# A change to a kernel

A Trainium2 kernel in Tile for eight cores. Each change is traced through the code before it is run; then its result is given, and at the end why.

## The inputs

From the reference program:

~~~python
kernel_name = 'mk_flamingo_gated_d2_seqx_r4_02be8a'
~~~

The reference program's inputs, by name, type and shape, before any split over the cores:

~~~text
x: bfloat16 [4, 512, 256]
ctx_1024: bfloat16 [4, 64, 256]
g_xattn: bfloat16 [2]
g_ffn: bfloat16 [2]
L0_xattn_Wq: bfloat16 [256, 256]
L0_xattn_Wk: bfloat16 [256, 256]
L0_xattn_Wv: bfloat16 [256, 256]
L0_xattn_Wo: bfloat16 [256, 256]
L0_ffn_gate_w: bfloat16 [8, 256]
L0_ffn_W1: bfloat16 [8, 256, 1024]
L0_ffn_b1: bfloat16 [8, 1024]
L0_ffn_W2: bfloat16 [8, 1024, 256]
L0_ffn_b2: bfloat16 [8, 256]
L0_ffn_sW1: bfloat16 [256, 1024]
L0_ffn_sb1: bfloat16 [1024]
L0_ffn_sW2: bfloat16 [1024, 256]
L0_ffn_sb2: bfloat16 [256]
L1_xattn_Wq: bfloat16 [256, 256]
L1_xattn_bq: bfloat16 [256]
L1_xattn_Wk: bfloat16 [256, 256]
L1_xattn_bk: bfloat16 [256]
L1_xattn_Wv: bfloat16 [256, 256]
L1_xattn_bv: bfloat16 [256]
L1_xattn_ln_gamma: bfloat16 [256]
L1_xattn_ln_beta: bfloat16 [256]
L1_ffn_Wr: bfloat16 [256, 8]
L1_ffn_W1: bfloat16 [8, 256, 1024]
L1_ffn_b1: bfloat16 [8, 1024]
L1_ffn_W2: bfloat16 [8, 1024, 256]
L1_ffn_b2: bfloat16 [8, 256]
~~~

## The kernel

This version passes the check below. Parts that the changes do not touch are left out, as marked.

~~~python
import concourse.bass as bass
import concourse.tile as tile
from concourse import mybir
from concourse.replica_groups import get_cc_xor_peer_info
F32 = mybir.dt.float32
BF = mybir.dt.bfloat16
U32 = mybir.dt.uint32
ALU = mybir.AluOpType
ACT = mybir.ActivationFunctionType
AX = mybir.AxisListType
I32 = mybir.dt.int32
PE, AC = mybir.EngineType.PE, mybir.EngineType.Activation
NE = 8
NB = 11
NS = 8
EPS = 1e-5
WARM0 = 16
def input_shard_spec():
    return {
        "x": (("core_a", "core_b"), "hbm", None),
        "ctx_1024": (("core_a", "core_b"), None, None),
    }
def kernel(tc, ins, outs):
# ... lines 24 to 26 left out
    with ExitStack() as st:
        cp = st.enter_context(tc.sbuf_pool(name="const", bufs=1))
        wk = st.enter_context(tc.sbuf_pool(name="work", bufs=2))
        hp = st.enter_context(tc.sbuf_pool(name="hid", bufs=3))
        ps = st.enter_context(tc.psum_pool(name="ps", bufs=1))
        def pst(shape, dt, tag, bufs):
            return ps.tile(shape, dt, name=tag, tag=tag, bufs=bufs)
        ones = cp.tile([128, 256], BF, name="ones")
        nc.vector.memset(ones[:], 1.0)
        def keep_warm(n):
            p = pst([128, 256], F32, "Y", 2)
            for _ in range(n):
                nc.tensor.matmul(p[:], lhsT=ones[:, 0:128], rhs=ones[:], start=True, stop=True)
        keep_warm(WARM0)
        ident = cp.tile([128, 128], BF, name="ident")
# ... lines 42 to 44 left out
        gt = cp.tile([128, 4], BF, name="gt")
        nc.gpsimd.dma_start(out=gt[:, 0:2], in_=ins["g_xattn"][None, :].to_broadcast([128, 2]))
        x_bf = cp.tile([128, 2, 256], BF, name="x_bf")
        ctx_sb = cp.tile([64, 256], BF, name="ctx_sb")
        def loadw(nm, eng):
            t = cp.tile([128, 2, 256], BF, name=nm, tag="wnat", bufs=4)
            eng.dma_start(out=t[:], in_=ins[nm].rearrange("(k p) d -> p k d", p=128))
            return t
# ... lines 53 to 58 left out
        sW = cp.tile([128, 8, 512], BF, name="sW", tag="t8")
# ... lines 60 to 64 left out
        rowsB = cp.tile([128, 128], BF, name="rowsB")
# ... lines 66 to 69 left out
        b1 = [cp.tile([8, 1024], BF, name=f"b1_{l}") for l in range(2)]
        b2 = [cp.tile([9, 256], BF, name=f"b2_{l}") for l in range(2)]
        wall = {}
        def loadall(l, u):
            wall[l, u] = t = cp.tile([128, 8, 2048], BF, name=f"wall_{l}_{u}")
            if u == 1:
                nc.sync.dma_start(out=t[:].rearrange("p e (k f) -> p (e k) f", k=2),
                                  in_=ins[f"L{l}_ffn_W1"].rearrange("e (k p) f -> p (e k) f", p=128))
            else:
                nc.sync.dma_start(out=t[:].rearrange("p e (c d) -> p (e c) d", c=8),
                                  in_=ins[f"L{l}_ffn_W2"].rearrange("e (c p) d -> p (e c) d", p=128))
# ... lines 81 to 89 left out
        bkb = cp.tile([64, 256], BF, name="bkb")
        nc.sync.dma_start(out=bkb[:], in_=ins["L1_xattn_bk"][None, :].to_broadcast([64, 256]))
        bvb = cp.tile([64, 256], BF, name="bvb")
        nc.sync.dma_start(out=bvb[:], in_=ins["L1_xattn_bv"][None, :].to_broadcast([64, 256]))
        gam = cp.tile([128, 256], BF, name="gam")
        nc.sync.dma_start(out=gam[:], in_=ins["L1_xattn_ln_gamma"][None, :].to_broadcast([128, 256]))
        bet = cp.tile([128, 256], BF, name="bet")
        nc.sync.dma_start(out=bet[:], in_=ins["L1_xattn_ln_beta"][None, :].to_broadcast([128, 256]))
        wr = cp.tile([128, 2, 8], BF, name="wr")
# ... lines 99 to 104 left out
        iota8 = cp.tile([128, 8], F32, name="iota8")
        nc.gpsimd.iota(iota8[:], pattern=[[1, 8]], base=0, channel_multiplier=0, allow_small_or_imprecise_dtypes=True)
        iotaP = cp.tile([128, 1], F32, name="iotaP")
        nc.gpsimd.iota(iotaP[:], pattern=[[0, 1]], base=0, channel_multiplier=1, allow_small_or_imprecise_dtypes=True)
        mhalf = cp.tile([128, 2], F32, name="mhalf")
        nc.gpsimd.memset(mhalf[:], -0.5)
        bm16 = cp.tile([128, 8, 16], F32, name="bm16")
        nc.gpsimd.memset(bm16[:], 1.0)
        nc.gpsimd.affine_select(out=bm16[:], in_=bm16[:], pattern=[[-16, 8], [0, 16]], compare_op=ALU.is_ge,
                                fill=0.0, base=0, channel_multiplier=1)
        nc.gpsimd.affine_select(out=bm16[:], in_=bm16[:], pattern=[[16, 8], [0, 16]], compare_op=ALU.is_ge,
                                fill=0.0, base=15, channel_multiplier=-1)
        iota128 = cp.tile([128, 128], BF, name="iota128")
        nc.gpsimd.iota(iota128[:], pattern=[[1, 128]], base=0, channel_multiplier=0, allow_small_or_imprecise_dtypes=True)
        iotaN = cp.tile([128, NB], F32, name="iotaN")
        nc.gpsimd.iota(iotaN[:], pattern=[[-128, NB]], base=2048, channel_multiplier=0, allow_small_or_imprecise_dtypes=True)
        iotaB = cp.tile([128, NB], F32, name="iotaB")
        nc.gpsimd.iota(iotaB[:], pattern=[[1, NB]], base=0, channel_multiplier=0, allow_small_or_imprecise_dtypes=True)
        upper = cp.tile([128, 128], BF, name="upper")
        nc.gpsimd.memset(upper[:], 1.0)
        nc.gpsimd.affine_select(out=upper[:], in_=upper[:], pattern=[[1, 128]], compare_op=ALU.is_gt,
                                fill=0.0, base=0, channel_multiplier=-1)
        DV = mybir.EngineType.DVE
        ordered = tc.manual_schedule(engines={PE, AC, DV})
        ordered.__enter__()
        warm = cp.tile([128, 1], F32, name="warm")
        nc.scalar.activation(warm[:], ones[:, 0:1], ACT.Gelu)
        tg = cp.tile([128, 4], F32, name="tg")
        tgh = cp.tile([128, 1], F32, name="tgh")
        def copy(eng, dst, src):
            (nc.vector.tensor_copy if eng == "v" else nc.scalar.copy)(dst, src)
        def transp(dst, src_list, eng, rows=128):
            n = len(src_list)
            p = pst([128, n, 128], BF, "tp", 2)
            for i, s in enumerate(src_list):
                nc.tensor.transpose(p[:, i, 0:rows], s, ident[0:rows, 0:rows])
            copy(eng, dst, p[:, :, 0:rows])
        def rstd(mv, nm):
            rs = cp.tile([128, 2], F32, name=f"rs_{nm}")
            ve = wk.tile([128, 2], F32, name="ve", tag="ve")
            nc.vector.tensor_scalar(ve[:], mv[:, :, 1], EPS, None, op0=ALU.add)
            nc.gpsimd.tensor_tensor(rs[:], ve[:], mhalf[:], op=ALU.pow)
            return rs
        def ln_stats(srcs, nm):
            mv = wk.tile([128, 2, 2], F32, name="mv", tag="mv")
            st6 = wk.tile([128, 2, 6], F32, name="bst", tag="bst")
            for i in range(2):
                nc.vector.bn_stats(st6[:, i, :], srcs[i])
            for i in range(2):
                nc.vector.bn_aggr(mv[:, i, :], st6[:, i, :])
            return mv, rstd(mv, nm)
        ctxT = cp.tile([128, 2, 64], BF, name="ctxT")
        transp(ctxT[:], [ctx_sb[:, 0:128], ctx_sb[:, 128:256]], "v", rows=64)
        def wT(w, e0, e1):
            t = cp.tile([128, 2, 256], BF, name="wT", tag="wT", bufs=3)
            for k in range(2):
                transp(t[:, k, :].rearrange("p (j o) -> p j o", j=2),
                       [w[:, j, 128 * k:128 * k + 128] for j in range(2)], e0 if k == 0 else e1)
            return t
        at16 = cp.tile([128, 8192], BF, name="at16", tag="t16")
        def proj(wt, tag):
            p = pst([128, 2, 64], F32, tag, 2)
            for j in range(2):
                for k in range(2):
                    nc.tensor.matmul(p[:, j, :], lhsT=wt[:, k, 128 * j:128 * j + 128], rhs=ctxT[:, k, :],
                                     start=(k == 0), stop=(k == 1))
            return p
        kbd, vbd = (at16[:, o:o + 1024].rearrange("p (j h s) -> p j h s", j=2, h=8) for o in (0, 1024))
        KW = at16[:, 2048:4096].rearrange("p (k j f) -> p k j f", k=2, j=2)
        VW = at16[:, 4096:6144].rearrange("p (q d) -> p q d", q=8)
        wk0T = wT(wk0, "v", "s")
        pk = proj(wk0T, "Y")
        mv, rs = ln_stats([x_bf[:, i, :] for i in range(2)], "a0")
# ... lines 178 to 182 left out
        vT = cp.tile([128, 2, 64], F32, name="vT")
# ... lines 184 to 187 left out
        xnk = cp.tile([128, 2, 256], BF, name="xn", tag="xn", bufs=2)
        xnT = cp.tile([128, 2, 256], BF, name="xnT", tag="xnT", bufs=2)
        for i in range(2):
            nc.vector.tensor_scalar(xnk[:, i, :], x_bf[:, i, :], mv[:, i, 0:1], rs[:, i:i + 1],
                                    op0=ALU.subtract, op1=ALU.mult)
        def make_KW(j):
            for k in range(2):
                p = pst([128, 512], F32, "A", 2)
                nc.tensor.matmul(p[:], lhsT=wq0[:, j, 128 * k:128 * k + 128], rhs=kbd[:, j].rearrange("p h s -> p (h s)"),
                                 start=True, stop=True)
                copy("v" if k == 0 else "s", KW[:, k, j, :], p[:])
# ... lines 199 to 204 left out
        vsum = cp.tile([128, 2], F32, name="vsum")
        nc.vector.tensor_reduce(vsum[:], vT[:], axis=AX.X, op=ALU.add)
        vsb = cp.tile([128, 2, 128], BF, name="vsb")
        nc.vector.tensor_copy(vsb[:], vsum[:, :, None].to_broadcast([128, 2, 128]))
        nc.vector.tensor_scalar(tgh[:], tg[:, 0:1], 0.5, None, op0=ALU.mult)
        sgT = cp.tile([128, 8, 256], BF, name="sgT", tag="h4")
        def scores(q):
            p = pst([128, 2, 256], F32, "A", 2)
            for u in range(2):
                pr = 2 * q + u
                j, hh = pr // 4, pr % 4
                for k in range(2):
                    nc.tensor.matmul(p[:, u, :], lhsT=KW[:, k, j, 128 * hh:128 * hh + 128], rhs=xnT[:, k, :],
                                     start=(k == 0), stop=(k == 1))
            nc.scalar.activation(sgT[:, 2 * q:2 * q + 2, :], p[:], ACT.Tanh, scale=0.125)
        def values(q):
            p = pst([128, 2, 256], F32, "Y", 2)
            for u in range(2):
                pr = 2 * q + u
                j, hh = pr // 4, pr % 4
                nc.tensor.matmul(p[:, u, :], lhsT=vbd[:, j].rearrange("p h s -> p (h s)")[:, 128 * hh:128 * hh + 128],
                                 rhs=wo0T[:, j, :], start=True, stop=True)
            nc.vector.tensor_scalar(VW[:, 2 * q:2 * q + 2, :], p[:], tgh[:], None, op0=ALU.mult)
        x1 = cp.tile([128, 2, 256], F32, name="x1", tag="xres", bufs=2)
        ao = [pst([128, 256], F32, "acc", 2) for i in range(2)]
        def attend(q):
            for pr in (2 * q, 2 * q + 1):
                for i in range(2):
                    nc.tensor.matmul(ao[i][:], lhsT=sgT[:, pr, 128 * i:128 * i + 128], rhs=VW[:, pr, :],
                                     start=(pr == 0), stop=(pr == 7))
# ... lines 235 to 246 left out
        xc = cp.tile([128, 2, 256], F32, name="xc", tag="xres", bufs=2)
# ... lines 248 to 250 left out
        bTs = cp.tile([128, 128], F32, name="bTs")
        gateT = cp.tile([128, 2, 8], BF, name="gateT")
        transp(bTs[:, None, :], [rowsB[:]], "s")
        nc.gpsimd.tensor_copy(gateT[:], bTs[:, 10:26].rearrange("p (k e) -> p k e", k=2))
        bqT = cp.tile([128, 2], BF, name="bqT")
# ... lines 256 to 259 left out
        keep_warm(8)
        def x_make0(i):
            nc.vector.tensor_tensor(x1[:, i, :], xc[:, i, :], ao[i][:], op=ALU.add)
        M1 = cp.tile([128, 2, 256], BF, name="M1")
        bqB = cp.tile([128, 256], F32, name="bqB")
        gamt = cp.tile([128, 256], F32, name="gamt")
        x1b = cp.tile([128, 2, 256], F32, name="x1b")
        def l1_context():
            wts = []
            for nm, w in (("wk1T", wk1), ("wv1T", wv1)):
                t = cp.tile([128, 2, 256], BF, name="wT", tag="wT", bufs=3)
                for k in range(2):
                    transp(t[:, k, :].rearrange("p (j o) -> p j o", j=2),
                           [w[:, j, 128 * k:128 * k + 128] for j in range(2)], "v")
                    yield
                wts.append(t)
            kv1 = []
            for nm, wt, bb in (("k1", wts[0], bkb), ("v1", wts[1], bvb)):
                p = pst([64, 256], F32, "tp", 2)
                for k in range(2):
                    nc.tensor.matmul(p[:], lhsT=ctxT[:, k, :], rhs=wt[:, k, :], start=(k == 0), stop=(k == 1))
                t = cp.tile([64, 256], BF, name=nm)
                nc.vector.tensor_tensor(t[:], p[:], bb[:], op=ALU.add)
                kv1.append(t)
                yield
            yield
            kvp = pst([128, 2, 128], F32, "tp", 2)
            for j in range(2):
                nc.tensor.matmul(kvp[:, j, :], lhsT=kv1[0][:, 128 * j:128 * j + 128], rhs=kv1[1][:, 128 * j:128 * j + 128],
                                 start=True, stop=True)
            kvbd = cp.tile([128, 2, 128], BF, name="kvbd")
            for j in range(2):
                nc.vector.scalar_tensor_tensor(kvbd[:, j, :], kvp[:, j, :], 0.25, bm16[:].rearrange("p a b -> p (a b)"),
                                               op0=ALU.mult, op1=ALU.mult)
            yield
            yield
            for k in range(2):
                mp = pst([128, 256], F32, "tp", 2)
                for j in range(2):
                    nc.tensor.matmul(mp[:, 128 * j:128 * j + 128], lhsT=wq1[:, j, 128 * k:128 * k + 128],
                                     rhs=kvbd[:, j, :], start=True, stop=True)
                nc.vector.tensor_copy(M1[:, k, :], mp[:])
                nc.vector.tensor_tensor(M1[:, k, 128 * k:128 * k + 128], mp[:, 128 * k:128 * k + 128], ident[:], op=ALU.add)
                yield
            yield
            cs = pst([128, 256], F32, "tp", 2)
            for k in range(2):
                nc.tensor.matmul(cs[:], lhsT=ones[:, 0:128], rhs=M1[:, k, :], start=(k == 0), stop=(k == 1))
            for k in range(2):
                nc.vector.scalar_tensor_tensor(M1[:, k, :], cs[:], -1.0 / 256, M1[:, k, :], op0=ALU.mult, op1=ALU.add)
            yield
            bqp = pst([128, 2, 128], F32, "tp", 2)
            for j in range(2):
                nc.tensor.matmul(bqp[:, j, :], lhsT=bqT[:, j:j + 1].to_broadcast([128, 128]), rhs=kvbd[:, j, :],
                                 start=True, stop=True)
            nc.vector.tensor_copy(bqB[:], bqp[:].rearrange("p a b -> p (a b)"))
            nc.gpsimd.tensor_scalar(gamt[:], gam[:], tg[:, 1:2], None, op0=ALU.mult)
            bett = cp.tile([128, 256], F32, name="bett")
            nc.gpsimd.tensor_scalar(bett[:], bet[:], tg[:, 1:2], None, op0=ALU.mult)
            for i in range(2):
                nc.gpsimd.tensor_tensor(x1b[:, i, :], x1[:, i, :], bett[:], op=ALU.add)
            yield
        hS = cp.tile([128, 8, 256], BF, name="hS", tag="h4")
        def moe(l, x_in, lag, x_make=None, extra=iter(())):
            xn = cp.tile([128, 2, 256], BF, name="xn", tag="xn", bufs=2)
            xT = cp.tile([128, 2, 256], BF, name="xnT", tag="xnT", bufs=2)
            mv = wk.tile([128, 2, 2], F32, name="mv", tag="mv")
            for i in range(2):
                if x_make is not None:
                    x_make(i)
                st6 = wk.tile([128, 6], F32, name="bst", tag="bst")
                nc.vector.bn_stats(st6[:], x_in[:, i, :])
                nc.vector.bn_aggr(mv[:, i, :], st6[:])
                nc.vector.tensor_scalar(xn[:, i, :], x_in[:, i, :], mv[:, i, 0:1], None, op0=ALU.subtract)
                transp(xT[:, :, 128 * i:128 * i + 128], [xn[:, i, 0:128], xn[:, i, 128:256]], "s")
            rs = rstd(mv, f"f{l}")
            rw = gateT if l == 0 else wr
            nb = 9 if l == 0 else 8
            def ct(shape, nm, dt=F32):
                return cp.tile(shape, dt, name=f"{nm}{l}")
            hAll = cp.tile([128, NS, 8, 128], BF, name="hAll", tag="t16")
            acc = [pst([128, 256], F32, "acc", 2) for i in range(2)]
            def adv(g, n=1):
                for _ in range(n):
                    next(g, None)
            def shared():
                xs = cp.tile([128, 2, 256], BF, name="xs", tag="xnT", bufs=2)
                for i in range(2):
                    dg = wk.tile([128, 128], BF, name="dg", tag="dg")
                    nc.scalar.activation(dg[:], ident[:], ACT.Copy, scale=rs[:, i:i + 1])
                    p = pst([128, 2, 128], F32, "Y", 2)
                    for k in range(2):
                        nc.tensor.matmul(p[:, k, :], lhsT=xn[:, i, 128 * k:128 * k + 128], rhs=dg[:], start=True, stop=True)
                    nc.scalar.copy(xs[:, :, 128 * i:128 * i + 128], p[:])
                yield
                for c2 in range(4):
                    p = pst([128, 2, 256], F32, "Y", 2)
                    for u in range(2):
                        c = 2 * c2 + u
                        for k in range(2):
                            nc.tensor.matmul(p[:, u, :], lhsT=sW1[:, k, 128 * c:128 * c + 128], rhs=xs[:, k, :],
                                             start=(k == 0), stop=(k == 1))
                    for u in range(2):
                        c = 2 * c2 + u
                        nc.scalar.activation(hS[:, c, :], p[:, u, :], ACT.Gelu, bias=bTs[:, c:c + 1])
                    yield
                for c in range(8):
                    for i in range(2):
                        nc.tensor.matmul(acc[i][:], lhsT=hS[:, c, 128 * i:128 * i + 128], rhs=sW2[:, c, :],
                                         start=(c == 0), stop=False)
                    yield
            gs = shared() if l == 0 else iter(())
            lp = pst([128, 2, 8], F32, "tp", 2)
            for i in range(2):
                for k in range(2):
                    nc.tensor.matmul(lp[:, i, :], lhsT=xT[:, k, 128 * i:128 * i + 128], rhs=rw[:, k, :],
                                     start=(k == 0), stop=(k == 1))
            keep_warm(4 if l == 0 else 6)
            mx = ct([128, 2, 8], "mx")
            mi = ct([128, 2, 8], "mi", U32)
            for i in range(2):
                nc.vector.max(mx[:, i, :], lp[:, i, :])
# ... lines 382 to 395 left out
            nc.gpsimd.tensor_tensor(dd[:], mx[:, :, 0:1], mx[:, :, 1:2], op=ALU.subtract)
            nc.gpsimd.tensor_tensor(dd[:, :, 0], dd[:, :, 0], rs[:], op=ALU.mult)
            th = ct([128, 2, 1], "th")
            nc.scalar.activation(th[:], dd[:], ACT.Tanh, scale=0.5)
            ww = ct([128, 2, 2], "ww")
            nc.gpsimd.tensor_scalar(ww[:, :, 0:1], th[:], 0.5, 0.5, op0=ALU.mult, op1=ALU.add)
            nc.gpsimd.tensor_scalar(ww[:, :, 1:2], th[:], -0.5, 0.5, op0=ALU.mult, op1=ALU.add)
            hi = ct([128, 8], "hi")
            nc.vector.tensor_scalar(hi[:], pp[:, 2, :], 128.5, None, op0=ALU.is_gt)
            nbe = ct([128, 8], "nbe")
            nc.vector.scalar_tensor_tensor(nbe[:], pp[:, 2, :], 0.5, hi[:], op0=ALU.is_gt, op1=ALU.add)
            bs9 = ct([128, 9], "bs9")
            nc.gpsimd.memset(bs9[:, 0:1], 0.0)
            nc.vector.tensor_tensor_scan(bs9[:, 1:9], nbe[:], nbe[:], 0.0, op0=ALU.add, op1=ALU.bypass)
            key = ct([128, 2, 8], "key")
            nc.vector.scalar_tensor_tensor(key[:], bs9[:, None, 0:8].to_broadcast([128, 2, 8]), 128.0, pp[:, 0:2, :],
                                           op0=ALU.mult, op1=ALU.add)
            ge = ct([128, NB, 7], "ge")
            nc.vector.tensor_tensor(ge[:], bs9[:, None, 1:8].to_broadcast([128, NB, 7]),
                                    iotaB[:, :, None].to_broadcast([128, NB, 7]), op=ALU.is_le)
            jk = ct([128, 2, 2, 8], "jk")
            nc.vector.tensor_tensor(jk[:], m[:], key[:, :, None, :].to_broadcast([128, 2, 2, 8]), op=ALU.mult)
            eidx = ct([128, NB + 1], "eidx", I32)
            with nc.allow_low_precision("small integer counts"):
                nc.vector.tensor_reduce(eidx[:, 0:NB], ge[:], axis=AX.X, op=ALU.add)
            kk = ct([128, 2, 2], "kk")
            nc.vector.tensor_reduce(kk[:], jk[:], axis=AX.X, op=ALU.add)
            nc.gpsimd.tensor_copy(eidx[:, NB:NB + 1], bs9[:, 8:9])
            oh = ct([8, NB], "oh", BF)
            nc.gpsimd.tensor_scalar(oh[:], eidx[0:8, 0:NB], iotaP[0:8, 0:1], None, op0=ALU.is_equal)
            d = ct([128, 2, 2, NB], "d", I32)
            nc.vector.tensor_tensor(d[:], iotaN[:, None, None, :].to_broadcast([128, 2, 2, NB]),
                                    kk[:, :, :, None].to_broadcast([128, 2, 2, NB]), op=ALU.add)
            nc.vector.tensor_scalar(d[:], d[:], 2047, None, op0=ALU.bitwise_and)
            col = ct([128, 2, NB], "col")
            nc.vector.tensor_tensor(col[:], d[:, :, 0, :], d[:, :, 1, :], op=ALU.min)
            wb = ct([128, 2, 2, NB], "wb")
            nc.gpsimd.tensor_scalar(wb[:], d[:], 127.5, None, op0=ALU.is_lt)
            nc.gpsimd.tensor_tensor(wb[:], wb[:], ww[:, :, :, None].to_broadcast([128, 2, 2, NB]), op=ALU.mult)
            cw = ct([128, 2, NB], "cw")
            nc.gpsimd.tensor_tensor(cw[:], wb[:, :, 0, :], wb[:, :, 1, :], op=ALU.add)
            comb = cp.tile([128, 2, 9], BF, name=f"comb{l}")
            nc.gpsimd.memset(comb[:], 1.0)
            mw = ct([128, 2, 2, 8], "mw")
            nc.gpsimd.tensor_tensor(mw[:], m[:], ww[:, :, :, None].to_broadcast([128, 2, 2, 8]), op=ALU.mult)
            nc.gpsimd.tensor_tensor(comb[:, :, 0:8], mw[:, :, 0, :], mw[:, :, 1, :], op=ALU.add)
            w1f = wall[l, 1][:].rearrange("p e f -> p (e f)")
            w2f = wall[l, 2][:].rearrange("p e f -> p (e f)")
            if l == 0:
                adv(gs, 2)
            else:
                keep_warm(8)
            def load_experts(lo, hi, eng):
                return nc.values_load_multi_w_load_instructions(
                    eidx[0:1, lo:hi], engines=[eng], min_val=0, max_val=7,
                    skip_runtime_bounds_check_because="it counts 7 comparisons, so it is in 0..7")[1]
            ev_pe = load_experts(0, NS, PE)
            nblk = nc.values_load_multi_w_load_instructions(
                eidx[0:1, NB:NB + 1], min_val=0, max_val=NB,
                skip_runtime_bounds_check_because="512 assignments fill at most 11 blocks")[1][0]
            cT = cp.tile([9, 2, 128], BF, name=f"cT{l}")
            def bias_rows():
                cTp = pst([9, 2, 128], BF, "tp", 2)
                for i in range(2):
                    nc.tensor.transpose(cTp[0:nb, i, :], comb[:, i, 0:nb], ident[:])
                nc.vector.tensor_copy(cT[0:nb], cTp[0:nb])
                yield
                for i in range(2):
                    nc.tensor.matmul(acc[i][:], lhsT=cT[0:nb, i, :], rhs=b2[l][0:nb, :], start=(l == 1), stop=False)
                yield
            gb = bias_rows()
            bb = ct([128, 8, NB], "bb")
            def w1_steps(b, epe, hb):
                S = wk.tile([128, 2, 128], BF, name="S", tag="S", bufs=3)
                for i in range(2):
                    nc.vector.tensor_scalar(S[:, i, :], iota128[:], col[:, i, b:b + 1], rs[:, i:i + 1],
                                            op0=ALU.is_equal, op1=ALU.mult)
                yield
                xg = pst([128, 2, 128], F32, "tp", 2)
                for h in range(2):
                    for i in range(2):
                        nc.tensor.matmul(xg[:, h, :], lhsT=xn[:, i, 128 * h:128 * h + 128], rhs=S[:, i, :],
                                         start=(i == 0), stop=(i == 1))
                xgT = wk.tile([128, 2, 128], BF, name="xgT", tag="xgT", bufs=3)
                nc.vector.tensor_copy(xgT[:], xg[:])
                yield
                for c4 in range(2):
                    p = pst([128, 4, 128], F32, "A", 2)
                    for u in range(4):
                        c = 4 * c4 + u
                        for k in range(2):
                            nc.tensor.matmul(p[:, u, :], lhsT=w1f[:, bass.ds(epe * 2048 + (1024 * k + 128 * c), 128)],
                                             rhs=xgT[:, k, :], start=(k == 0), stop=(k == 1))
                        if u == 3:
                            for c in range(4 * c4, 4 * c4 + 4):
                                nc.scalar.activation(hb[:, c, :], p[:, c - 4 * c4, :], ACT.Gelu, bias=bb[:, c, b:b + 1])
                        yield
            def w2_steps(b, epe, hb, stop):
                Sw = wk.tile([128, 2, 128], BF, name="Sw", tag="Sw", bufs=2)
                for i in range(2):
                    nc.vector.tensor_scalar(Sw[:, i, :], iota128[:], col[:, i, b:b + 1], cw[:, i, b:b + 1],
                                            op0=ALU.is_equal, op1=ALU.mult)
                yield
                y = pst([128, 256], F32, "Y", 2)
                for c in range(8):
                    nc.tensor.matmul(y[:], lhsT=hb[:, c, :], rhs=w2f[:, bass.ds(epe * 2048 + 256 * c, 256)],
                                     start=(c == 0), stop=(c == 7))
                    if c == 2:
                        STp = pst([128, 2, 128], BF, "tp", 2)
                        for i in range(2):
                            nc.tensor.transpose(STp[:, i, :], Sw[:, i, :], ident[:])
                        ST = wk.tile([128, 2, 128], BF, name="ST", tag="ST", bufs=2)
                        nc.vector.tensor_copy(ST[:], STp[:])
                    yield
                ysb = wk.tile([128, 256], BF, name="ysb", tag="ysb", bufs=2)
                nc.vector.tensor_copy(ysb[:], y[:])
                yield
                for i in range(2):
                    nc.tensor.matmul(acc[i][:], lhsT=ST[:, i, :], rhs=ysb[:], start=False, stop=stop)
                yield
            g1 = [w1_steps(b, ev_pe[b], hAll[:, b]) for b in range(NS)]
            g2 = [w2_steps(b, ev_pe[b], hAll[:, b], b == NS - 1) for b in range(NS)]
            adv(g1[0], 2)
            bbp = pst([128, 8, NB], F32, "tp", 2)
            for c in range(8):
                nc.tensor.matmul(bbp[:, c, :], lhsT=b1[l][:, 128 * c:128 * c + 128], rhs=oh[:], start=True, stop=True)
            nc.scalar.copy(bb[:], bbp[:])
            adv(g1[1])
            for t in range(NS + lag + 1):
                b2i = t - lag
                if b2i == 0:
                    adv(g2[0])
                for c in range(8):
                    if t < NS:
                        adv(g1[t])
                        adv(gs)
                    if c == 3 and t + 1 < NS:
                        adv(g1[t + 1])
                    if 0 <= b2i < NS:
                        adv(g2[b2i])
                    if c == 5 and t + 2 < NS:
                        adv(g1[t + 2])
                    if c == 5 and 0 <= b2i + 1 < NS and b2i >= 0:
                        adv(g2[b2i + 1])
                    if c == 4 and 0 <= b2i - 1 < NS:
                        adv(g2[b2i - 1])
                    if b2i >= 1 and c % 2 == 1:
                        adv(extra)
                if 0 <= b2i < NS:
                    adv(g2[b2i])
                if t < 2:
                    adv(gb)
            adv(extra, 100)
            with tc.If(nblk > NS):
                e_pe = load_experts(NS, NB, PE)
                for b in range(NS, NB):
                    for _ in w1_steps(b, e_pe[b - NS], hAll[:, b - NS]):
                        pass
                    for _ in w2_steps(b, e_pe[b - NS], hAll[:, b - NS], b == NB - 1):
                        pass
            return acc
        acc = moe(0, x1, lag=4, x_make=x_make0, extra=l1_context())
        every = cp.tile([128, 8, 512], BF, name="every", tag="t8")
        nc.gpsimd.memset(every[:], 0.0)
        x2h = cp.tile([128, 2, 256], BF, name="x2h", tag="xn", bufs=2)
        x2t = cp.tile([128, 2, 256], F32, name="x2t")
        x2b = cp.tile([128, 2, 256], F32, name="x2b", tag="xres", bufs=2)
        xT1 = cp.tile([128, 2, 256], BF, name="xnT", tag="xnT", bufs=2)
        pa = pst([128, 2, 256], F32, "A", 2)
        chain = tc.manual_schedule(engines={mybir.EngineType.Pool})
        chain.__enter__()
        for i in range(2):
            nc.vector.scalar_tensor_tensor(x2h[:, i, :], acc[i][:], tg[:, 2:3], x1[:, i, :], op0=ALU.mult, op1=ALU.add)
        for i in range(2):
            transp(xT1[:, :, 128 * i:128 * i + 128], [x2h[:, i, 0:128], x2h[:, i, 128:256]], "s")
        for i in range(2):
            for k in range(2):
                nc.tensor.matmul(pa[:, i, :], lhsT=xT1[:, k, 128 * i:128 * i + 128], rhs=M1[:, k, :],
                                 start=(k == 0), stop=(k == 1))
        keep_warm(30)
        mv, rs1 = ln_stats([x2h[:, i, :] for i in range(2)], "a1")
        for i in range(2):
            nc.scalar.activation(x2t[:, i, :], acc[i][:], ACT.Copy, scale=tg[:, 2:3])
            nc.gpsimd.tensor_tensor(x2b[:, i, :], x2t[:, i, :], x1b[:, i, :], op=ALU.add)
        w = [wk.tile([128, 256], F32, name="w", tag="w") for i in range(2)]
        for i in range(2):
            nc.vector.scalar_tensor_tensor(w[i][:], pa[:, i, :], rs1[:, i:i + 1], bqB[:], op0=ALU.mult, op1=ALU.add)
        mv, rs2 = ln_stats([w[i][:] for i in range(2)], "b1")
        x3 = cp.tile([128, 2, 256], F32, name="x3", tag="xres", bufs=2)
        for i in range(2):
            nc.vector.scalar_tensor_tensor(w[i][:], w[i][:], mv[:, i, 0:1], gamt[:], op0=ALU.subtract, op1=ALU.mult)
        def x_make1(i):
            nc.vector.scalar_tensor_tensor(x3[:, i, :], w[i][:], rs2[:, i:i + 1], x2b[:, i, :], op0=ALU.mult, op1=ALU.add)
        chain.__exit__(None, None, None)
        acc = moe(1, x3, lag=2, x_make=x_make1)
        mine = cp.tile([128, 2, 256], BF, name="mine", tag="xnT", bufs=2)
# ... lines 592 to 606 left out
        ov = out.rearrange("b (h i p) d -> p (b h) i d", h=2, p=128)
        nc.sync.dma_start(out=ov[:, 0], in_=mine[:])
        for q, (lo, hi) in enumerate(((1, 3), (3, 5), (5, 8))):
# ... lines 610 to 612 left out
~~~

## The check

Each version is built for the chip and then run in the instruction-level simulator with its race detector on. The run must end, and the outputs must be finite and agree with the reference within bounds. A version can fail by a data race, a semaphore race, a deadlock, NaN or inf, wrong values, a read of memory that it has not written, or a refusal by the build. The simulator fills memory that was never written with NaN and refuses most reads of bytes that still belong to an earlier tile. Tile gives a tile its slot at its first write; tiles of one tag take their slots in the order in which the code first writes them, while other ready work may be reordered; a deadlock over slots is found when the kernel is built. The race detector takes semaphore waits and drains, with what follows from them, as order. Queue order serves between TensorE's matmuls and transposes, except in the row-tile case below; on another engine it does not order a compute instruction's write after an earlier compute instruction's read, whatever the distance. It also counts as data races, when nothing orders them, two engines on one PSUM bank and 32-partition quadrant, reads included; two matmuls from different row tiles of one tiling mode into one bank and quadrant; and two Pool instructions in which different Q7 cores both read or both write the same 16 partitions, the cores being counted from each operand's start partition. A wait on an engine's compute instruction covers its earlier compute instructions. Most reads of SBUF or PSUM bytes last written under another tensor's name are refused, padding included.

## Change 1, to the kernel above

~~~diff
--- before.py
+++ after.py
@@ -11,8 +11,8 @@
 I32 = mybir.dt.int32
 PE, AC = mybir.EngineType.PE, mybir.EngineType.Activation
 NE = 8
-NB = 11
-NS = 8
+RING = 4
+MINC = 40
 EPS = 1e-5
 WARM0 = 16
 def input_shard_spec():
@@ -114,12 +114,8 @@
                                 fill=0.0, base=0, channel_multiplier=1)
         nc.gpsimd.affine_select(out=bm16[:], in_=bm16[:], pattern=[[16, 8], [0, 16]], compare_op=ALU.is_ge,
                                 fill=0.0, base=15, channel_multiplier=-1)
-        iota128 = cp.tile([128, 128], BF, name="iota128")
-        nc.gpsimd.iota(iota128[:], pattern=[[1, 128]], base=0, channel_multiplier=0, allow_small_or_imprecise_dtypes=True)
-        iotaN = cp.tile([128, NB], F32, name="iotaN")
-        nc.gpsimd.iota(iotaN[:], pattern=[[-128, NB]], base=2048, channel_multiplier=0, allow_small_or_imprecise_dtypes=True)
-        iotaB = cp.tile([128, NB], F32, name="iotaB")
-        nc.gpsimd.iota(iotaB[:], pattern=[[1, NB]], base=0, channel_multiplier=0, allow_small_or_imprecise_dtypes=True)
+        iota1 = cp.tile([128, 256], BF, name="iota1")
+        nc.gpsimd.iota(iota1[:], pattern=[[1, 256]], base=1, channel_multiplier=0, allow_small_or_imprecise_dtypes=True)
         upper = cp.tile([128, 128], BF, name="upper")
         nc.gpsimd.memset(upper[:], 1.0)
         nc.gpsimd.affine_select(out=upper[:], in_=upper[:], pattern=[[1, 128]], compare_op=ALU.is_gt,
@@ -314,7 +310,7 @@
                                  start=True, stop=True)
             nc.vector.tensor_copy(bqB[:], bqp[:].rearrange("p a b -> p (a b)"))
             nc.gpsimd.tensor_scalar(gamt[:], gam[:], tg[:, 1:2], None, op0=ALU.mult)
-            bett = cp.tile([128, 256], F32, name="bett")
+            bett = cp.tile([128, 256], F32, name="bett", tag="wnat", bufs=4)
             nc.gpsimd.tensor_scalar(bett[:], bet[:], tg[:, 1:2], None, op0=ALU.mult)
             for i in range(2):
                 nc.gpsimd.tensor_tensor(x1b[:, i, :], x1[:, i, :], bett[:], op=ALU.add)
@@ -337,7 +333,7 @@
             nb = 9 if l == 0 else 8
             def ct(shape, nm, dt=F32):
                 return cp.tile(shape, dt, name=f"{nm}{l}")
-            hAll = cp.tile([128, NS, 8, 128], BF, name="hAll", tag="t16")
+            hAll = cp.tile([128, RING, 8, 256], BF, name="hAll", tag="t16")
             acc = [pst([128, 256], F32, "acc", 2) for i in range(2)]
             def adv(g, n=1):
                 for _ in range(n):
@@ -347,13 +343,13 @@
                 for i in range(2):
                     dg = wk.tile([128, 128], BF, name="dg", tag="dg")
                     nc.scalar.activation(dg[:], ident[:], ACT.Copy, scale=rs[:, i:i + 1])
-                    p = pst([128, 2, 128], F32, "Y", 2)
+                    p = pst([128, 2, 128], F32, "A", 2)
                     for k in range(2):
                         nc.tensor.matmul(p[:, k, :], lhsT=xn[:, i, 128 * k:128 * k + 128], rhs=dg[:], start=True, stop=True)
                     nc.scalar.copy(xs[:, :, 128 * i:128 * i + 128], p[:])
                 yield
                 for c2 in range(4):
-                    p = pst([128, 2, 256], F32, "Y", 2)
+                    p = pst([128, 2, 256], F32, "A", 2)
                     for u in range(2):
                         c = 2 * c2 + u
                         for k in range(2):
@@ -369,6 +365,11 @@
                                          start=(c == 0), stop=False)
                     yield
             gs = shared() if l == 0 else iter(())
+            bb = ct([128, 8, 8], "bb")
+            bbp = pst([128, 8, 8], F32, "Y", 2)
+            for c in range(8):
+                nc.tensor.matmul(bbp[:, c, :], lhsT=b1[l][:, 128 * c:128 * c + 128], rhs=ident[0:8, 0:8], start=True, stop=True)
+            nc.scalar.copy(bb[:], bbp[:])
             lp = pst([128, 2, 8], F32, "tp", 2)
             for i in range(2):
                 for k in range(2):
@@ -400,40 +401,15 @@
             ww = ct([128, 2, 2], "ww")
             nc.gpsimd.tensor_scalar(ww[:, :, 0:1], th[:], 0.5, 0.5, op0=ALU.mult, op1=ALU.add)
             nc.gpsimd.tensor_scalar(ww[:, :, 1:2], th[:], -0.5, 0.5, op0=ALU.mult, op1=ALU.add)
-            hi = ct([128, 8], "hi")
-            nc.vector.tensor_scalar(hi[:], pp[:, 2, :], 128.5, None, op0=ALU.is_gt)
-            nbe = ct([128, 8], "nbe")
-            nc.vector.scalar_tensor_tensor(nbe[:], pp[:, 2, :], 0.5, hi[:], op0=ALU.is_gt, op1=ALU.add)
-            bs9 = ct([128, 9], "bs9")
-            nc.gpsimd.memset(bs9[:, 0:1], 0.0)
-            nc.vector.tensor_tensor_scan(bs9[:, 1:9], nbe[:], nbe[:], 0.0, op0=ALU.add, op1=ALU.bypass)
-            key = ct([128, 2, 8], "key")
-            nc.vector.scalar_tensor_tensor(key[:], bs9[:, None, 0:8].to_broadcast([128, 2, 8]), 128.0, pp[:, 0:2, :],
-                                           op0=ALU.mult, op1=ALU.add)
-            ge = ct([128, NB, 7], "ge")
-            nc.vector.tensor_tensor(ge[:], bs9[:, None, 1:8].to_broadcast([128, NB, 7]),
-                                    iotaB[:, :, None].to_broadcast([128, NB, 7]), op=ALU.is_le)
-            jk = ct([128, 2, 2, 8], "jk")
-            nc.vector.tensor_tensor(jk[:], m[:], key[:, :, None, :].to_broadcast([128, 2, 2, 8]), op=ALU.mult)
-            eidx = ct([128, NB + 1], "eidx", I32)
-            with nc.allow_low_precision("small integer counts"):
-                nc.vector.tensor_reduce(eidx[:, 0:NB], ge[:], axis=AX.X, op=ALU.add)
-            kk = ct([128, 2, 2], "kk")
-            nc.vector.tensor_reduce(kk[:], jk[:], axis=AX.X, op=ALU.add)
-            nc.gpsimd.tensor_copy(eidx[:, NB:NB + 1], bs9[:, 8:9])
-            oh = ct([8, NB], "oh", BF)
-            nc.gpsimd.tensor_scalar(oh[:], eidx[0:8, 0:NB], iotaP[0:8, 0:1], None, op0=ALU.is_equal)
-            d = ct([128, 2, 2, NB], "d", I32)
-            nc.vector.tensor_tensor(d[:], iotaN[:, None, None, :].to_broadcast([128, 2, 2, NB]),
-                                    kk[:, :, :, None].to_broadcast([128, 2, 2, NB]), op=ALU.add)
-            nc.vector.tensor_scalar(d[:], d[:], 2047, None, op0=ALU.bitwise_and)
-            col = ct([128, 2, NB], "col")
-            nc.vector.tensor_tensor(col[:], d[:, :, 0, :], d[:, :, 1, :], op=ALU.min)
-            wb = ct([128, 2, 2, NB], "wb")
-            nc.gpsimd.tensor_scalar(wb[:], d[:], 127.5, None, op0=ALU.is_lt)
-            nc.gpsimd.tensor_tensor(wb[:], wb[:], ww[:, :, :, None].to_broadcast([128, 2, 2, NB]), op=ALU.mult)
-            cw = ct([128, 2, NB], "cw")
-            nc.gpsimd.tensor_tensor(cw[:], wb[:, :, 0, :], wb[:, :, 1, :], op=ALU.add)
+            pos1 = ct([128, 2, 8], "pos1")
+            nc.vector.scalar_tensor_tensor(pos1[:], pp[:, 0:2, :], 1.0, msum[:], op0=ALU.add, op1=ALU.mult)
+            cnt = ct([128, 8], "cnt")
+            cols = ct([128, 8], "cols", I32)
+            nc.vector.tensor_scalar(cols[:], pp[:, 2, :], float(MINC), None, op0=ALU.max)
+            nc.vector.tensor_copy(cnt[:], pp[:, 2, :])
+            off9 = ct([128, 9], "off9")
+            nc.gpsimd.memset(off9[:, 0:1], 0.0)
+            offi = ct([128, 8], "offi", I32)
             comb = cp.tile([128, 2, 9], BF, name=f"comb{l}")
             nc.gpsimd.memset(comb[:], 1.0)
             mw = ct([128, 2, 2, 8], "mw")
@@ -441,18 +417,35 @@
             nc.gpsimd.tensor_tensor(comb[:, :, 0:8], mw[:, :, 0, :], mw[:, :, 1, :], op=ALU.add)
             w1f = wall[l, 1][:].rearrange("p e f -> p (e f)")
             w2f = wall[l, 2][:].rearrange("p e f -> p (e f)")
+            ys = [pst([128, 2, 256], F32, "Y", 2) for _ in range(2)]
+            for h in range(4):
+                nc.tensor.matmul(ys[h // 2][:, h % 2, :], lhsT=ones[:, 0:128], rhs=ones[:], start=True, stop=True)
             if l == 0:
                 adv(gs, 2)
-            else:
-                keep_warm(8)
-            def load_experts(lo, hi, eng):
+            def load(src, engines, lo, hi):
                 return nc.values_load_multi_w_load_instructions(
-                    eidx[0:1, lo:hi], engines=[eng], min_val=0, max_val=7,
-                    skip_runtime_bounds_check_because="it counts 7 comparisons, so it is in 0..7")[1]
-            ev_pe = load_experts(0, NS, PE)
-            nblk = nc.values_load_multi_w_load_instructions(
-                eidx[0:1, NB:NB + 1], min_val=0, max_val=NB,
-                skip_runtime_bounds_check_because="512 assignments fill at most 11 blocks")[1][0]
+                    src, engines=engines, min_val=lo, max_val=hi,
+                    skip_runtime_bounds_check_because="counts and running counts of at most 256 and 512 choices")[1]
+            def one_hot(e, marked=True):
+                S = wk.tile([128, 2, 256], BF, name="S", tag="S", bufs=2)
+                for i in range(2):
+                    o, a = S[:, i, :], iota1[:]
+                    if marked:
+                        o, a = o.shape_from_register(dv1[e]), a.shape_from_register(dv1[e])
+                    nc.vector.tensor_scalar(o, a, pos1[:, i, e:e + 1], rs[:, i:i + 1], op0=ALU.is_equal, op1=ALU.mult)
+                return S
+            pe1 = [nc.tensor.shape_register(e) for e in range(8)]
+            ac1 = [nc.scalar.shape_register(e) for e in range(8)]
+            dv1 = [nc.vector.shape_register(e) for e in range(8)]
+            dv2 = [nc.vector.shape_register(8 + e) for e in range(8)]
+            S0 = one_hot(0, marked=False)
+            nv = load(cols[0:1, 0:8], [PE, AC, DV], MINC, 256)
+            for e in (0, 4):
+                r4 = range(e, e + 4)
+                nc.tensor.move_shape(pe1[e:e + 4], [[(1, nv[x])] for x in r4])
+                nc.scalar.move_shape(ac1[e:e + 4], [[(1, nv[x])] for x in r4])
+                nc.vector.move_shape(dv2[e:e + 4], [[(1, nv[x]), (256, 2)] for x in r4])
+                nc.vector.move_shape(dv1[e:e + 4], [[(1, nv[x])] for x in r4])
             cT = cp.tile([9, 2, 128], BF, name=f"cT{l}")
             def bias_rows():
                 cTp = pst([9, 2, 128], BF, "tp", 2)
@@ -464,101 +457,114 @@
                     nc.tensor.matmul(acc[i][:], lhsT=cT[0:nb, i, :], rhs=b2[l][0:nb, :], start=(l == 1), stop=False)
                 yield
             gb = bias_rows()
-            bb = ct([128, 8, NB], "bb")
-            def w1_steps(b, epe, hb):
-                S = wk.tile([128, 2, 128], BF, name="S", tag="S", bufs=3)
-                for i in range(2):
-                    nc.vector.tensor_scalar(S[:, i, :], iota128[:], col[:, i, b:b + 1], rs[:, i:i + 1],
-                                            op0=ALU.is_equal, op1=ALU.mult)
-                yield
-                xg = pst([128, 2, 128], F32, "tp", 2)
+            yc = cp.tile([128, 2, 768], BF, name=f"yc{l}", tag="yc")
+            ST = cp.tile([128, 4, 256], BF, name=f"ST{l}", tag="ST")
+            ov = []
+            def scatter_weights():
+                nc.vector.tensor_tensor_scan(off9[:, 1:9], cnt[:], cnt[:], 0.0, op0=ALU.add, op1=ALU.bypass)
+                nc.vector.tensor_copy(offi[:], off9[:, 0:8])
+                key = ct([128, 2, 8], "key")
+                nc.vector.tensor_tensor(key[:], pos1[:], off9[:, None, 0:8].to_broadcast([128, 2, 8]), op=ALU.add)
+                jk = ct([128, 2, 2, 8], "jk")
+                nc.vector.tensor_tensor(jk[:], m[:], key[:, :, None, :].to_broadcast([128, 2, 2, 8]), op=ALU.mult)
+                kk = ct([128, 2, 2, 2], "kk")
+                nc.vector.tensor_reduce(kk[:, 0], jk[:], axis=AX.X, op=ALU.add)
+                nc.vector.tensor_scalar(kk[:, 1], kk[:, 0], -256.0, None, op0=ALU.add)
+                ov.extend(load(offi[0:1, 0:8], [DV], 0, 512))
+                yield
+                for hf in range(2):
+                    Sw = wk.tile([128, 2, 256], BF, name="Sw", tag="Sw", bufs=1)
+                    for i in range(2):
+                        t1 = wk.tile([128, 256], BF, name="swt", tag="swt", bufs=1)
+                        for k, o in ((0, Sw[:, i, :]), (1, t1[:])):
+                            nc.vector.tensor_scalar(o, iota1[:], kk[:, hf, i, k:k + 1], ww[:, i, k:k + 1],
+                                                    op0=ALU.is_equal, op1=ALU.mult)
+                        nc.vector.tensor_tensor(Sw[:, i, :], Sw[:, i, :], t1[:], op=ALU.add)
+                        yield
+                    for u in range(2):
+                        STp = pst([128, 2, 128], BF, "tp", 2)
+                        for i in range(2):
+                            nc.tensor.transpose(STp[:, i, :], Sw[:, i, 128 * u:128 * u + 128], ident[:])
+                        nc.vector.tensor_copy(ST[:, 2 * hf + u, :], STp[:].rearrange("p i t -> p (i t)"))
+                        yield
+            gw = scatter_weights()
+            def w1_steps(e):
+                hb = hAll[:, e % RING]
+                S = S0 if e == 0 else one_hot(e)
+                yield
+                xg = pst([128, 2, 256], F32, "tp", 2)
                 for h in range(2):
                     for i in range(2):
-                        nc.tensor.matmul(xg[:, h, :], lhsT=xn[:, i, 128 * h:128 * h + 128], rhs=S[:, i, :],
-                                         start=(i == 0), stop=(i == 1))
-                xgT = wk.tile([128, 2, 128], BF, name="xgT", tag="xgT", bufs=3)
-                nc.vector.tensor_copy(xgT[:], xg[:])
-                yield
-                for c4 in range(2):
-                    p = pst([128, 4, 128], F32, "A", 2)
-                    for u in range(4):
-                        c = 4 * c4 + u
+                        nc.tensor.matmul(xg[:, h, :].shape_from_register(pe1[e]), lhsT=xn[:, i, 128 * h:128 * h + 128],
+                                         rhs=S[:, i, :].shape_from_register(pe1[e]), start=(i == 0), stop=(i == 1))
+                xgT = wk.tile([128, 2, 256], BF, name="xgT", tag="xgT", bufs=2)
+                nc.vector.tensor_copy(xgT[:].shape_from_register(dv2[e]), xg[:].shape_from_register(dv2[e]))
+                yield
+                for c2 in range(4):
+                    p = pst([128, 2, 256], F32, "A", 2)
+                    for u in range(2):
+                        c = 2 * c2 + u
                         for k in range(2):
-                            nc.tensor.matmul(p[:, u, :], lhsT=w1f[:, bass.ds(epe * 2048 + (1024 * k + 128 * c), 128)],
-                                             rhs=xgT[:, k, :], start=(k == 0), stop=(k == 1))
-                        if u == 3:
-                            for c in range(4 * c4, 4 * c4 + 4):
-                                nc.scalar.activation(hb[:, c, :], p[:, c - 4 * c4, :], ACT.Gelu, bias=bb[:, c, b:b + 1])
-                        yield
-            def w2_steps(b, epe, hb, stop):
-                Sw = wk.tile([128, 2, 128], BF, name="Sw", tag="Sw", bufs=2)
-                for i in range(2):
-                    nc.vector.tensor_scalar(Sw[:, i, :], iota128[:], col[:, i, b:b + 1], cw[:, i, b:b + 1],
-                                            op0=ALU.is_equal, op1=ALU.mult)
-                yield
-                y = pst([128, 256], F32, "Y", 2)
-                for c in range(8):
-                    nc.tensor.matmul(y[:], lhsT=hb[:, c, :], rhs=w2f[:, bass.ds(epe * 2048 + 256 * c, 256)],
-                                     start=(c == 0), stop=(c == 7))
-                    if c == 2:
-                        STp = pst([128, 2, 128], BF, "tp", 2)
-                        for i in range(2):
-                            nc.tensor.transpose(STp[:, i, :], Sw[:, i, :], ident[:])
-                        ST = wk.tile([128, 2, 128], BF, name="ST", tag="ST", bufs=2)
-                        nc.vector.tensor_copy(ST[:], STp[:])
+                            nc.tensor.matmul(p[:, u, :].shape_from_register(pe1[e]),
+                                             lhsT=w1f[:, 2048 * e + 1024 * k + 128 * c:2048 * e + 1024 * k + 128 * c + 128],
+                                             rhs=xgT[:, k, :].shape_from_register(pe1[e]), start=(k == 0), stop=(k == 1))
+                    for u in range(2):
+                        c = 2 * c2 + u
+                        nc.scalar.activation(hb[:, c, :].shape_from_register(ac1[e]), p[:, u, :].shape_from_register(ac1[e]),
+                                             ACT.Gelu, bias=bb[:, c, e:e + 1])
                     yield
-                ysb = wk.tile([128, 256], BF, name="ysb", tag="ysb", bufs=2)
-                nc.vector.tensor_copy(ysb[:], y[:])
-                yield
-                for i in range(2):
-                    nc.tensor.matmul(acc[i][:], lhsT=ST[:, i, :], rhs=ysb[:], start=False, stop=stop)
-                yield
-            g1 = [w1_steps(b, ev_pe[b], hAll[:, b]) for b in range(NS)]
-            g2 = [w2_steps(b, ev_pe[b], hAll[:, b], b == NS - 1) for b in range(NS)]
+            def w2_steps(e):
+                hb = hAll[:, e % RING]
+                y = ys[e % 2]
+                for h in range(2):
+                    for c in range(8):
+                        o = 2048 * e + 256 * c + 128 * h
+                        nc.tensor.matmul(y[:, h, :].shape_from_register(pe1[e]), lhsT=w2f[:, o:o + 128],
+                                         rhs=hb[:, c, :].shape_from_register(pe1[e]), start=(c == 0), stop=(c == 7))
+                        if c % 2:
+                            yield
+                nc.vector.tensor_copy(yc[:, :, bass.ds(ov[e], 256)], y[:])
+                yield
+            g1 = [w1_steps(e) for e in range(8)]
+            g2 = [w2_steps(e) for e in range(8)]
             adv(g1[0], 2)
-            bbp = pst([128, 8, NB], F32, "tp", 2)
-            for c in range(8):
-                nc.tensor.matmul(bbp[:, c, :], lhsT=b1[l][:, 128 * c:128 * c + 128], rhs=oh[:], start=True, stop=True)
-            nc.scalar.copy(bb[:], bbp[:])
             adv(g1[1])
-            for t in range(NS + lag + 1):
+            for t in range(8 + lag):
                 b2i = t - lag
-                if b2i == 0:
-                    adv(g2[0])
-                for c in range(8):
-                    if t < NS:
+                for q in range(4):
+                    if t < 8:
                         adv(g1[t])
                         adv(gs)
-                    if c == 3 and t + 1 < NS:
+                    if q == 1 and t + 1 < 8:
                         adv(g1[t + 1])
-                    if 0 <= b2i < NS:
-                        adv(g2[b2i])
-                    if c == 5 and t + 2 < NS:
+                    if 0 <= b2i < 8:
+                        adv(g2[b2i], 2)
+                    if q == 2 and t + 2 < 8:
                         adv(g1[t + 2])
-                    if c == 5 and 0 <= b2i + 1 < NS and b2i >= 0:
-                        adv(g2[b2i + 1])
-                    if c == 4 and 0 <= b2i - 1 < NS:
-                        adv(g2[b2i - 1])
-                    if b2i >= 1 and c % 2 == 1:
+                    if t >= 1:
+                        adv(gw)
+                    if b2i >= 1:
                         adv(extra)
-                if 0 <= b2i < NS:
+                if 0 <= b2i < 8:
                     adv(g2[b2i])
                 if t < 2:
                     adv(gb)
+                adv(gs, 2)
             adv(extra, 100)
-            with tc.If(nblk > NS):
-                e_pe = load_experts(NS, NB, PE)
-                for b in range(NS, NB):
-                    for _ in w1_steps(b, e_pe[b - NS], hAll[:, b - NS]):
-                        pass
-                    for _ in w2_steps(b, e_pe[b - NS], hAll[:, b - NS], b == NB - 1):
-                        pass
+            for j in range(4):
+                yt = pst([128, 256], BF, "tp", 2)
+                for h in range(2):
+                    nc.tensor.transpose(yt[:, 128 * h:128 * h + 128], yc[:, h, 128 * j:128 * j + 128], ident[:])
+                ysb = wk.tile([128, 256], BF, name="ysb", tag="ysb", bufs=2)
+                copy("v" if j % 2 == 0 else "s", ysb[:], yt[:])
+                for i in range(2):
+                    nc.tensor.matmul(acc[i][:], lhsT=ST[:, j, 128 * i:128 * i + 128], rhs=ysb[:], start=False, stop=(j == 3))
             return acc
-        acc = moe(0, x1, lag=4, x_make=x_make0, extra=l1_context())
+        acc = moe(0, x1, lag=3, x_make=x_make0, extra=l1_context())
         every = cp.tile([128, 8, 512], BF, name="every", tag="t8")
         nc.gpsimd.memset(every[:], 0.0)
         x2h = cp.tile([128, 2, 256], BF, name="x2h", tag="xn", bufs=2)
-        x2t = cp.tile([128, 2, 256], F32, name="x2t")
+        x2t = cp.tile([128, 2, 256], F32, name="x2t", tag="h4")
         x2b = cp.tile([128, 2, 256], F32, name="x2b", tag="xres", bufs=2)
         xT1 = cp.tile([128, 2, 256], BF, name="xnT", tag="xnT", bufs=2)
         pa = pst([128, 2, 256], F32, "A", 2)
@@ -577,7 +583,7 @@
         for i in range(2):
             nc.scalar.activation(x2t[:, i, :], acc[i][:], ACT.Copy, scale=tg[:, 2:3])
             nc.gpsimd.tensor_tensor(x2b[:, i, :], x2t[:, i, :], x1b[:, i, :], op=ALU.add)
-        w = [wk.tile([128, 256], F32, name="w", tag="w") for i in range(2)]
+        w = [cp.tile([128, 256], F32, name="w", tag="wT", bufs=3) for i in range(2)]
         for i in range(2):
             nc.vector.scalar_tensor_tensor(w[i][:], pa[:, i, :], rs1[:, i:i + 1], bqB[:], op0=ALU.mult, op1=ALU.add)
         mv, rs2 = ln_stats([w[i][:] for i in range(2)], "b1")
~~~

### Trace

1. The hunks, in order.
 - Constants: `NB`, `NS` go; `RING = 4`, `MINC = 40` come.
 - `iota128`, `iotaN`, `iotaB` go; `iota1` [128,256] BF holds 1..256.
 - `bett` moves to tag `wnat`, bufs=4.
 - `hAll` becomes [128,4,8,256] in `t16`.
 - `shared()` takes PSUM tag `A` in place of `Y`.
 - `bb`/`bbp` are computed early, in `Y`.
 - Block routing is replaced by `pos1`, `cnt`, `cols`, `off9`, `offi`.
 - `ys`: two `Y` tiles, pre-filled by ones-matmuls.
 - Shape registers; `scatter_weights`; new `w1_steps`/`w2_steps`; compact `yc`; final transposes into `acc`.
 - `x2t` moves to `h4`, `w` to `wT`.

2. Sizes. `hAll`: 4·8·256·2 = 16384 B, equal to the old 8·8·128·2 and to `at16` 8192·2. `x2t` is 2 KiB F32 in `h4`, whose slot is 8·256·2 = 4 KiB. `w` is 1 KiB in `wT`, slot 1 KiB. `bett` is 1 KiB in `wnat`, slot 1 KiB. New: `yc` 3 KiB, `ST` 2 KiB, `S` 2·1 KiB, `xgT` 2·1 KiB, `Sw` 1 KiB, `swt` 0.5 KiB. Removed: old `S` and `xgT` 3·0.5 KiB each, `Sw`, `ST` and `ysb` partly. The growth is about 6 KiB less savings from `x2t`, `w`, `bett`, `d`, `wb`, `ge` and the like (2+2+1+~2 KiB). The total cannot be formed, since lines are left out, and the net is small.

3. PSUM: tags `Y`, `tp`, `A`, `acc`, two banks each, make 8. The widest tile, [128,2,256] F32, is 2 KiB, one bank. No new tag appears.

4. Is there a `Y` slot deadlock? The order in a layer is `bbp` (slot 0), `keep_warm` (slot 1), then `ys[0]`, `ys[1]`. `ys` holds both `Y` slots until the last `w2_steps`. Between them no other `Y` allocation may occur: `shared` uses `A`, `keep_warm(8)` was removed, and the y tile is gone. After layer 0, `keep_warm(30)` takes a slot released by `ys[0]`'s last reader, the copy of expert 6. This closes.

5. `A` users: `shared` and `w1_steps` each finish within a yield; the readers follow in ACT order. In `shared`, each p is written and read before the yield. `tp` users include `lp`, `xg`, `cTp`, `STp`, `yt` and `extra`, all read in the same step. `l1_context` uses likewise allocate and consume inside one step. No hold crosses a yield.

6. Slots in SBUF. `S` bufs=2: `S0`, then `one_hot(1)` in `adv(g1[1])`, then `one_hot(2)` at t=0, q=2. `S0` was read by `adv(g1[0],2)`. S1's readers: g1[1]'s second step is at t=0, q=1, before S2's step. At t=1, q=2, S3 is written over S1, already read. This closes. `xgT` bufs=2: g1[0]'s xgT is used through t=0; g1[1]'s is written at t=0, q=1; g1[2]'s is written at t=1, q=1 after expert 0's last reading at t=0. Does each generator have enough steps? g1[e] has S, xg, four c2: the four `adv(g1[t])` at t run all four c2. This closes.

7. Ring: hb of expert e in slot e%4. Layer 0, lag 3: g2[0] runs at t=3 while g1[4] writes slot 0 at t=4. g2[e] has 8 yields in its matmul loops plus one copy: four trips of 2, then `adv(g2[b2i])` resumes past the eighth and copies. So every reading of expert 0 ends at t=3. Layer 1, lag 2, is looser.

8. Shared path: `adv(gs,2)` gives xs and c2=0. The generator has 1+4+8 = 13 yields. Loop: 4 + 2 per t, so by t=1 twelve more, the last done. The first `acc` matmul has start at c=0. `gb` advances at the end of t=0 and t=1 and accumulates `acc` at the second step. In t=0, 6 steps plus the first two gives 8 (three c's), so `acc` start precedes the bias. In layer 1 `gs` is empty and the bias has start=True; the final `yt` matmuls come later. `acc` ends with stop at j=3.

9. The `gw` generator: first yield after the key and load; then per half two yields plus two, total 9. `adv(gw)` from t≥1, 4 per t, finishes in t=3. In layer 0, `g2[0]`'s copy reads `ov[0]` at the end of t=3; `ov` was extended at t=1. In layer 1, lag 2, `g2[0]` copies at the end of t=2, after t=1. This closes. `Sw` and `swt` bufs=1: the hf=1 `Sw` is first written after the hf=0 transposes in code order.

10. Offsets. `pos1 = (pp+1)*msum`, with `msum` in left-out lines. `yc` columns: offset plus 256, with offset at most 512, gives 768, in bounds. The copy writes 256 columns per expert; the next expert overwrites the tail from its own offset. Total of real columns is 256·2 = 512. Every column below 512 is then finally the owner's, provided the experts go 0 to 7 in order; the copies run on one engine in order, and Tile tracks write after write. If counts end at 512, transposes read columns 0..511, all written. Sound.

11. Are copied columns of `ys` beyond cols[e] written? The ones-matmuls fill both banks with 128.0 over all 512 columns; later, stale finite values stay. `first_mm` clears bits, not data. Each h writes start at c=0 with its own half; h=1 opening clears bits of the bank only after h=0 is complete. Values 128·count are overwritten in `yc` or land beyond 512.

12. Reads of unwritten bytes at register shapes: `one_hot` writes nv columns, `xg` reads nv, `xgT` copies both halves of nv with (256,2), matmul p nv, activation nv, w2 reads nv. All consistent with nv = max(count, 40). Expert 0's `S0` is written in full. `MINC` above 0 avoids empty shapes.

13. How does Tile track register-shaped accesses? A shape register hides the size, and the access is presumably taken over the AP `hb[:, c, :]`. `move_shape` order: dims listed as (1,nv),(256,2), innermost first, give p, 2, nv. Sixteen DVE registers are indexed (`dv1` 0..7, `dv2` 8..15). The Trainium skill does not say how many exist. Across layers the same indices are rewritten by `move_shape` on the same sequencer, in program order after layer 0's uses.

14. Are those engines held in program order? `ordered` covers PE, ACT and DVE; its exit, if any, is not printed, and it is open at `moe`. Shape-register rewrites in layer 1 stay behind layer 0's uses.

15. Operand legality. `cols` from PSUM-or-SBUF `pp` on DVE, F32 to I32: `pp` was read on `nc.vector` before. `tensor_copy(cnt, pp)` one input. `pos1` has `pp` and `msum` as inputs; if both were PSUM, on a chip the second would read zeros, but `msum` is presumably an SBUF sum; its line is left out. `tensor_scalar(o, iota1, pos1, rs)` mirrors the old form. iota in BF up to 256 is exact. Half two: kk−256 against 1..256, ok. Gate positions: key = pos+1+off ranges 1..512, matched to column key−1. Correct. A zero pos1 matches nothing, since iota starts at 1.

16. `bb` with `ident[0:8,0:8]`: b1 [8,1024] times identity gives per-expert columns, bias `bb[:, c, e]`. `yt` is BF [128,256], 512 B; transposes of [128,128] BF. `w2` output is transposed: lhsT w2f[:, o:o+128] with o = 2048e+256c+128h matches "(e c) d". `ysb` rows are slots, `ST[:, j, tokens]` slot by token. Correct.

17. Reused tags: `x2t` in `h4` follows `sgT` and `hS`; `hS`'s readers are over. `w` in `wT` bufs=3: prior users wk0T, others and layer-1 `wT`s, all read by the end of `l1_context`; each w is used through `x_make1` with no later `wT`. `bett` in `wnat`: with 4 buffers, the slot reused belongs to an early weight. Which one depends on left-out loads: named wk0, wq0, wv0, wo0, then wk1, wq1, wv1. If seven use `wnat`, `bett` is eighth and takes the slot of the fourth, read in layer 0's attention. If it takes `wq1`'s or `wk1`'s, those are read earlier in `l1_context`. No cycle appears.

18. `extra` steps: adv for b2i≥1 in t=4..10, 28 calls, plus `adv(extra,100)`. `acc` for x1 is read elsewhere. The name `ov` inside `moe` is local.

19. Weighing: the riskiest new access is the full-width copy of `ys` into `yc` at `bass.ds(ov[e], 256)`; the ones-matmuls into `ys` and the 768 columns of `yc` close it. No printed line shows a certain fault; what stays open is the builder's handling of shape registers and the exact space. The forecast is a pass.

Verdict before the run: it passes the check (chance of passing: 66 in 100).

### Result

The version passed the check.

## Why change 1 passed

A near version read memory that it had not written, or went out of bounds:

~~~text
concourse.bass_interp.WorkerFailure: Worker process crashed during simulation: 1 (exit code 1), 2 (exit code 1), 3 (exit code 1), 4 (exit code 1), 5 (exit code 1), 6 (exit code 1), 7 (exit code 1), 8 (exit code 1)
Worker 1 raised RuntimeError: Attempt to read data for psum tensor Y_780 (id: 65) accessed memory that's potentially conflicting with
- Y_581 (line 33, id: 45)
(The other workers' errors are in this exception's `raised`, and on stderr.)
~~~

From that version to this one:

~~~diff
--- before.py
+++ after.py
@@ -344,5 +344,5 @@
                     dg = wk.tile([128, 128], BF, name="dg", tag="dg")
                     nc.scalar.activation(dg[:], ident[:], ACT.Copy, scale=rs[:, i:i + 1])
-                    p = pst([128, 2, 128], F32, "Y", 2)
+                    p = pst([128, 2, 128], F32, "A", 2)
                     for k in range(2):
                         nc.tensor.matmul(p[:, k, :], lhsT=xn[:, i, 128 * k:128 * k + 128], rhs=dg[:], start=True, stop=True)
@@ -350,5 +350,5 @@
                 yield
                 for c2 in range(4):
-                    p = pst([128, 2, 256], F32, "Y", 2)
+                    p = pst([128, 2, 256], F32, "A", 2)
                     for u in range(2):
                         c = 2 * c2 + u
@@ -418,8 +418,9 @@
             w1f = wall[l, 1][:].rearrange("p e f -> p (e f)")
             w2f = wall[l, 2][:].rearrange("p e f -> p (e f)")
+            ys = [pst([128, 2, 256], F32, "Y", 2) for _ in range(2)]
+            for h in range(4):
+                nc.tensor.matmul(ys[h // 2][:, h % 2, :], lhsT=ones[:, 0:128], rhs=ones[:], start=True, stop=True)
             if l == 0:
                 adv(gs, 2)
-            else:
-                keep_warm(8)
             def load(src, engines, lo, hi):
                 return nc.values_load_multi_w_load_instructions(
@@ -515,5 +516,5 @@
             def w2_steps(e):
                 hb = hAll[:, e % RING]
-                y = pst([128, 2, 256], F32, "Y", 2)
+                y = ys[e % 2]
                 for h in range(2):
                     for c in range(8):
~~~

The riskiest read is `nc.vector.tensor_copy(yc[:, :, bass.ds(ov[e], 256)], y[:])`. It takes all 256 columns of each half, while the matmuls write only `nv[e]` columns, from `MINC = 40` up to 256.

In the near version, `y = pst([128, 2, 256], F32, "Y", 2)` made a new tile for each expert. The columns past `nv[e]` therefore still belonged to the bank's previous tile. The message names Y_780 read over Y_581; Y_780 is this `y`: every other printed "Y" tile that is read has been written whole first, and the lines left out are the same in both versions. The rule comes from the check and the message: most reads of bytes last written under another tensor's name are refused, even where the values would not matter.

Here `ys` holds two tiles for the whole layer. Before any expert uses them, four matmuls of `ones`, one for each half of each tile, write every column, 512 per tile. `y = ys[e % 2]` then reuses those names, so a tail holds 128.0 or an earlier expert's finite result under its own name. In `yc`, every tail column below 512 is rewritten by the later expert that owns it, and the transposes read only columns 0 to 511.

Both "Y" slots are now held through the expert loop. `shared()` takes "A" instead, and the `keep_warm(8)` that used "Y" is gone. Keeping them on "Y" beside the long-lived `ys` was not run.

On a chip. No chip run of this version is shown, and a pass in the simulator leaves that open.

The trace in hindsight. The forecast was right. Step 11 decided it: it asked whether the columns past the count are written and closed the question with the ones-matmuls. Step 10 showed that the tails are overwritten or stay unread, and step 4 followed the "Y" slots.

Step 11 is false in "Values 128·count": each ones-matmul leaves 128.0, whatever the count. Step 2 is false in listing `ysb` among what is removed: it is [128, 256] BF with bufs=2 before and after.

Steps 13 ("presumably"), 14 (whether `ordered` is still open), 15 (where `pp` and `msum` live) and 17 (who uses `wnat`) rested on left-out lines or a guess. The result settles that the space fits, that the sixteen vector shape registers are accepted, and that no slot deadlock exists in this build.

To carry over. When a change makes matmuls write a run-time number of columns but leaves a full-width copy out of the PSUM tile, check that the tile's remaining columns were written under that same tile's name. If long-lived tiles supply this, check that no other user of their tag needs a slot meanwhile.
